# A change to a kernel

A Trainium2 kernel in Tile for eight cores. Each change is traced through the code before it is run; then its result is given, and at the end why.

## The inputs

From the reference program:

~~~python
kernel_name = 'mk_seq_preln_d1_jaxref_r8_b6d8a0'
~~~

The reference program's inputs, by name, type and shape, before any split over the cores:

~~~text
L0_attn_x: bfloat16 [16, 512, 128]
L0_attn_wq: bfloat16 [128, 128]
L0_attn_wk: bfloat16 [128, 128]
L0_attn_wv: bfloat16 [128, 128]
L0_attn_wo: bfloat16 [128, 128]
L0_ffn_wqkv: bfloat16 [2, 128, 1536]
L0_ffn_q_scale: bfloat16 [2, 64]
L0_ffn_k_scale: bfloat16 [2, 64]
L0_ffn_wo: bfloat16 [2, 512, 128]
L0_ffn_ln_g: bfloat16 [2, 128]
L0_ffn_ln_b: bfloat16 [2, 128]
L0_ffn_w1: bfloat16 [2, 128, 682]
L0_ffn_b1: bfloat16 [2, 682]
L0_ffn_w2: bfloat16 [2, 341, 128]
L0_ffn_b2: bfloat16 [2, 128]
~~~

## The kernel

This version passes the check below. Parts that the changes do not touch are left out, as marked.

~~~python
import math
from contextlib import ExitStack
import numpy as np
import ml_dtypes
import concourse.tile as tile
from concourse import bass, mybir
from concourse.libnrt import PhysicalAddress, logical_to_physical_core_id
from concourse.kernels.custom_comms.operand import get_peer_info
BF = mybir.dt.bfloat16
F32 = mybir.dt.float32
I32 = mybir.dt.int32
ACTF = mybir.ActivationFunctionType
ALU = mybir.AluOpType
NB, S, D, HS = 2, 512, 128, 256
HID = 341
RG = [list(range(8))]
CH = ((0, 128), (128, 128), (256, 85))
FILL = 0.65
class _Base:
    def __init__(self, pool, shape, dt, name, tag, bufs, psum):
        self.pool, self.shape, self.dt, self.name = pool, list(shape), dt, name
        self.tag, self.bufs, self.psum = tag, bufs, psum
        self.real = None
        self.acc = []
        self.n = 0
        self.slot = None
        self.end = 0.0
        self.lastpe = None
class _V:
    def __init__(self, base, chain=(), shape=None, box=None):
        self.base, self.chain = base, chain
        self.shape = list(base.shape) if shape is None else shape
        self.box = box
# ... lines 34 to 47 left out
    def _full(self):
        return self.box if self.box is not None else [(0, d) for d in self.base.shape]
    def rearrange(self, pat, **kw):
        def parse(t):
            out, cur = [], None
            for w in t.replace("(", " ( ").replace(")", " ) ").split():
                if w == "(":
                    cur = []
                elif w == ")":
                    out.append(cur)
                    cur = None
                elif cur is not None:
                    cur.append(w)
                else:
                    out.append([w])
            return out
        lhs, rhs = (parse(t) for t in pat.split("->"))
        sz = dict(kw)
        for g, d in zip(lhs, self.shape):
            p = 1
            un = None
            for w in g:
                if w in sz:
                    p *= sz[w]
                else:
                    un = w
            if un is not None:
                sz[un] = d // p
        shape = []
        for g in rhs:
            p = 1
            for w in g:
                p *= sz[w]
            shape.append(p)
        return _V(self.base, self.chain + (("r", pat, kw),), shape, self._full())
    def unsqueeze(self, i):
        s = list(self.shape)
        s.insert(i, 1)
        return _V(self.base, self.chain + (("u", i),), s, self._full())
    def to_broadcast(self, shape):
        return _V(self.base, self.chain + (("b", list(shape)),), list(shape), self._full())
    def bitcast(self, dt):
        return _V(self.base, self.chain + (("c", dt),), self.shape, self._full())
    def get(self):
        b = self.base
        if b.real is None:
            kw = {"tag": b.tag} if b.tag else {}
            b.real = b.pool.tile(b.shape, b.dt, name=b.name, bufs=b.bufs, **kw)
        ap = b.real
        for c in self.chain:
            if c[0] == "g":
                ap = ap[c[1]]
            elif c[0] == "r":
                ap = ap.rearrange(c[1], **c[2])
            elif c[0] == "u":
                ap = ap.unsqueeze(c[1])
            elif c[0] == "b":
                ap = ap.to_broadcast(c[1])
            else:
                ap = ap.bitcast(c[1])
        return ap
# ... lines 109 to 111 left out
    def __init__(self, rec, pool, bufs, psum=False):
        self.rec, self.pool, self.bufs, self.psum = rec, pool, bufs, psum
    def tile(self, shape, dt, name=None, tag="", bufs=None):
        return _V(_Base(self.pool, shape, dt, name, tag, bufs or self.bufs, self.psum))
def _hit(a, b):
    return all(x[0] < y[1] and y[0] < x[1] for x, y in zip(a, b))
def _free(v):
    n = 1
    for d in v.shape[1:]:
        n *= d
    return n
class _Eng:
    def __init__(self, rec, name, real):
        self.rec, self.name, self.real = rec, name, real
    def __getattr__(self, meth):
        def call(*args, **kw):
            return self.rec.add(self.name, getattr(self.real, meth), meth, args, kw)
        return call
class _Macro:
    def __init__(self, rec, cost, lat):
        self.rec, self.c = rec, (cost, lat)
    def __enter__(self):
        self.rec.mac = [None, self.c]
    def __exit__(self, *a):
        self.rec.mac = None
        return False
class Recorder:
    def __init__(self, nc):
        self.nc = nc
        self.ops = []
        for n, e in (("tensor", nc.tensor), ("vector", nc.vector), ("scalar", nc.scalar), ("gpsimd", nc.gpsimd), ("sync", nc.sync)):
            setattr(self, n, _Eng(self, n, e))
        self.grp = None
        self.bonus = 0.0
        self.mac = None
    def cost(self, eng, meth, out, ins, kw):
# ... lines 148 to 161 left out
        if eng == "vector":
            fast = all(v.base.dt == BF for v in ins + [out]) and (meth == "tensor_copy" or not any(v.base.psum for v in ins))
            fast = fast and meth in ("tensor_copy", "tensor_tensor", "tensor_scalar")
            return n / 960.0 * (0.5 if fast else 1.0) + 0.07, 0.12
        if eng == "gpsimd":
            if meth == "memset":
                return 0.1 + n / 2000.0, 0.15
# ... lines 169 to 173 left out
        return 0.1, 0.1
    def add(self, eng, real, meth, args, kw, reads=(), writes=(), cost=None):
        out = kw.get("out", args[0] if args else None)
        vs = [a for a in list(args) + list(kw.values()) if isinstance(a, _V)]
# ... lines 178 to 228 left out
        def fn():
            g = lambda a: a.get() if isinstance(a, _V) else a
            return real(*[g(a) for a in args], **{k: g(a) for k, a in kw.items()})
# ... lines 232 to 239 left out
    def flex(self, choices, *args, **kw):
# ... lines 241 to 243 left out
        def square(out, x, _, op):
            return self.scalar.real.activation(out, x, ACTF.Square)
        def rows(out, x, r, op):
            for c in range(4):
                self.scalar.real.activation(out[:, c], x[:, c], ACTF.Copy, scale=r[:, c, 0:1])
        own = {"square": square, "rows": rows}
        g = lambda a: a.get() if isinstance(a, _V) else a
        for e, m in choices:
# ... lines 252 to 254 left out
            if o is None:
                o = self.add(e, r, m, args, kw)
                alts[e] = (cost, lat, o.fn)
            else:
# ... lines 259 to 262 left out
    def macro(self, cost, lat=0.2):
        return _Macro(self, cost, lat)
    def call(self, eng, fn, reads=(), writes=(), cost=(0.2, 2.0), after=()):
        o = self.add(eng, lambda: fn(), "call", (), {}, reads, writes, cost)
        for a in after:
            o.preds.setdefault(a.idx, 0)
        return o
    def claim(self, o, *views):
        for v in views:
            if v.base not in o.bases:
                o.bases.append(v.base)
                v.base.n += 1
# ... lines 275 to 288 left out
    def issue(self, preload, fill):
# ... lines 290 to 315 left out
        for o in ops:
            if o.table == "gelu":
                gl[o.grp] = gl.get(o.grp, 0) + 1
        t_eng = {e: 0.0 for e in ("tensor", "vector", "scalar", "gpsimd", "sync")}
        ready = {e: [] for e in t_eng}
        def push(o):
            for e in (o.alts or (o.eng,)):
                ready[e].append(o)
        def backlog(e, o, t):
            return sum(p.cost for p in ready[e] if p is not o and not p.alts and p.ready <= t + 0.3 and p.pri + p.bonus > o.pri + o.bonus)
        for o in ops:
            if o.npred == 0:
# ... lines 328 to 411 left out
def input_shard_spec():
    return {"L0_attn_x": (("core_a", "core_b", "hbm"), None, None)}
def _tables():
# ... lines 415 to 452 left out
    def dup(a):
        a = np.concatenate([a, a], axis=1).T
        return np.concatenate([a, a], axis=0)
# ... lines 456 to 461 left out
    mq[:] = np.tile(m.T, (2, 1))
# ... lines 463 to 479 left out
def _exact(tc, ins, cst_d, off, tabs, fin, scr):
    nc = tc.nc
    P = 128
    with ExitStack() as es:
        cp = es.enter_context(tc.sbuf_pool(name="xc", bufs=1))
        wk = es.enter_context(tc.sbuf_pool(name="xw", bufs=2))
        ps_s = es.enter_context(tc.psum_pool(name="xs", bufs=2))
        ps_m = es.enter_context(tc.psum_pool(name="xm", bufs=3))
        ps_a = es.enter_context(tc.psum_pool(name="xa", bufs=1))
        def pm(shape=(P, 512), dt=F32):
            return ps_m.tile(list(shape), dt, name="xpm", tag="pm")
        C = {}
        for n in tabs:
            C[n] = cp.tile([P, tabs[n].shape[1]], BF, name="x_" + n)
            nc.sync.dma_start(out=C[n][:], in_=cst_d[:, off[n]:off[n] + tabs[n].shape[1]])
        I = C["ident"][:]
        x_sb = cp.tile([P, NB * 4, D], BF, name="xx_sb")
        nc.sync.dma_start(out=x_sb[:], in_=ins["L0_attn_x"].rearrange("b (t p) d -> p (b t) d", p=P))
        w1a = cp.tile([P, 4, D], BF, name="xw1a")
        for i, n in enumerate(("wq", "wk", "wv", "wo")):
            nc.sync.dma_start(out=w1a[:, i, :], in_=ins["L0_attn_" + n][:, :])
        wqkv = cp.tile([P, 2, 1536], BF, name="xwqkv")
        nc.sync.dma_start(out=wqkv[:], in_=ins["L0_ffn_wqkv"].rearrange("l d n -> d l n"))
        wo2 = cp.tile([P, 2, 4, D], BF, name="xwo2")
        nc.sync.dma_start(out=wo2[:].rearrange("p l g n -> p (l g) n"), in_=ins["L0_ffn_wo"].rearrange("l (g p) n -> p (l g) n", p=P))
        w1r = cp.tile([P, 2, 2 * HID], BF, name="xw1r")
        nc.sync.dma_start(out=w1r[:], in_=ins["L0_ffn_w1"].rearrange("l d n -> d l n"))
        w2 = cp.tile([P, 2, 3, D], BF, name="xw2")
# ... lines 508 to 512 left out
        rows = cp.tile([1, 2, 512 + 2 * HID], BF, name="xrows")
# ... lines 514 to 518 left out
        one = cp.tile([1, 1], BF, name="xone")
        nc.vector.memset(one[:], 1.0)
        eps = cp.tile([P, 1], F32, name="xeps")
        nc.vector.memset(eps[:], 1e-5)
        wT = {}
        for i, n in enumerate(("q", "k")):
            pt = pm()
            nc.tensor.matmul(pt[:], lhsT=w1a[:, i, :], rhs=C["perm" + n][:], start=True, stop=True)
            wT[n] = cp.tile([P, 512], BF, name="xwT" + n)
            nc.vector.tensor_copy(wT[n][:], pt[:])
        wvo = cp.tile([P, 2, D], BF, name="xwvo")
# ... lines 530 to 533 left out
        def rsqrt(dst, src, tmp, bias):
            nc.scalar.activation(tmp, src, ACTF.Ln, bias=bias)
            nc.scalar.activation(dst, tmp, ACTF.Exp, scale=-0.5)
        def ln_tok(src, dst):
            st = wk.tile([P, 4, 6], F32, name="xst")
            mv = wk.tile([P, 4, 2], F32, name="xmv")
            for t in range(4):
                nc.vector.bn_stats(out=st[:, t, :], in_=src[:, t, :])
            for t in range(4):
                nc.vector.bn_aggr(out=mv[:, t, :], in_=st[:, t, :])
            rs = wk.tile([P, 4, 2], F32, name="xrs")
            rsqrt(rs[:, :, 1], mv[:, :, 1], rs[:, :, 0], eps[:])
            for t in range(4):
                nc.vector.tensor_scalar(dst[:, t, :], src[:, t, :], mv[:, t, 0:1], rs[:, t, 1:2],
                                        op0=ALU.subtract, op1=ALU.mult)
        def transpose4(src, pt):
            for t in range(4):
                nc.tensor.transpose(pt[:, t * P:(t + 1) * P], src[:, t, :], I)
        x1 = cp.tile([P, NB * 4, D], F32, name="xx1")
        xf = cp.tile([P, NB * 4, D], F32, name="xxf")
        def softmax(ss, pr, n, sc, scale):
            mx = wk.tile([P, n], F32, name=f"xmx{n}")
            nc.vector.tensor_reduce(mx[:], ss, axis=mybir.AxisListType.X, op=ALU.max)
            nc.vector.tensor_tensor(ss, ss, mx[:].unsqueeze(2).to_broadcast([P, n, sc]), op=ALU.subtract)
            nc.scalar.activation(pr, ss, ACTF.Exp, scale=scale)
        def attn1(b):
            xs = x_sb[:, 4 * b:4 * b + 4, :]
            xn = wk.tile([P, 4, D], BF, name="xxn")
# ... lines 562 to 564 left out
            xnT = wk.tile([P, S], BF, name="xxnT")
            nc.vector.tensor_copy(xnT[:], pt[:])
            v = wk.tile([P, 4, 16, 9], BF, name="xv")
# ... lines 568 to 572 left out
            merged = wk.tile([P, 4, D], BF, name="xmerged")
            for g in range(4):
                qk = {}
                for n in ("q", "k"):
                    pt = pm()
                    nc.tensor.matmul(pt[:], lhsT=wT[n][:, g * P:(g + 1) * P], rhs=xnT[:], start=True, stop=True)
                    qk[n] = wk.tile([P, S], BF, name="xqk" + n)
                    nc.vector.tensor_tensor(qk[n][:], pt[:], C["tab" + n][:], op=ALU.mult)
                av = ps_a.tile([P, 4, 4, 9], F32, name="xav", tag="pa")
                for jp in range(2):
                    for qt in range(4):
                        w = (qt + 1) * P
                        sc = ps_s.tile([P, 2, 512], F32, name="xsc", tag="sc")
# ... lines 586 to 588 left out
                        ss = wk.tile([P, 2, 512], F32, name="xss")
                        nc.vector.tensor_copy(ss[:, :, 0:w], sc[:, :, 0:w])
                        dg = ss[:, :, w - P:w]
                        nc.gpsimd.affine_select(out=dg, in_=dg, pattern=[[0, 2], [-1, P]], compare_op=ALU.is_ge,
                                                fill=-1e30, base=0, channel_multiplier=1)
                        pr = wk.tile([P, 2, 512], BF, name="xpr")
# ... lines 595 to 599 left out
                        pT = wk.tile([P, 2, 4, P], BF, name="xpT")
# ... lines 601 to 605 left out
                rl = wk.tile([P, 4, 4], F32, name="xrl")
                nc.vector.reciprocal(rl[:], av[:, :, :, 8])
                nc.vector.tensor_tensor(
                    merged[:, :, 32 * g:32 * g + 32].rearrange("p t (h d) -> p t h d", d=8), av[:, :, :, 0:8],
                    rl[:].unsqueeze(3).to_broadcast([P, 4, 4, 8]), op=ALU.mult)
            pt = pm(dt=BF)
            transpose4(merged, pt)
            mT = wk.tile([P, S], BF, name="xmT")
# ... lines 614 to 617 left out
            xb = x1[:, 4 * b:4 * b + 4, :]
            nc.vector.tensor_tensor(xb, py[:], xs, op=ALU.add)
            ln_tok(xb, xf[:, 4 * b:4 * b + 4, :])
        def prep(l):
            w = {}
            pc = pm((P, 16))
            r = rows
            for i, o in enumerate((0, 128, 256, 384)):
                nc.tensor.matmul(pc[:, i:i + 1], lhsT=r[:, l, o:o + P], rhs=one[:], start=True, stop=True)
            col = cp.tile([P, 16], F32, name=f"xcol{l}")
            nc.vector.tensor_copy(col[:, 0:4], pc[:, 0:4])
            lb = cp.tile([P, 1], BF, name=f"xlb{l}")
            nc.vector.tensor_copy(lb[:], pc[:, 3:4])
            for part in range(2):
                for i, (a, n) in enumerate(CH):
                    ci = 4 + part * 3 + i
                    cs = part * HID + a
                    nc.tensor.matmul(pc[0:n, ci:ci + 1], lhsT=r[:, l, 512 + cs:512 + cs + n], rhs=one[:], start=True, stop=False)
                    nc.tensor.matmul(pc[0:n, ci:ci + 1], lhsT=w1r[:, l, cs:cs + n], rhs=lb[:], start=False, stop=True)
                    nc.vector.tensor_copy(col[0:n, ci:ci + 1], pc[0:n, ci:ci + 1])
            w["col"] = col
            w["w1"] = cp.tile([P, 2 * HID], BF, name=f"xw1g{l}")
            nc.vector.tensor_scalar(w["w1"][:], w1r[:, l, :], col[:, 2:3], None, op0=ALU.mult)
            for n, ci in (("cq", 0), ("sq", 0), ("ck", 1), ("sk", 1)):
                w[n] = cp.tile([P, S], BF, name=f"x{n}{l}")
                nc.vector.tensor_scalar(w[n][:], C[n][:], col[:, ci:ci + 1], None, op0=ALU.mult)
            return w
        def to_T(b):
            xbf = wk.tile([P, 4, D], BF, name="xxbf")
            nc.gpsimd.tensor_copy(xbf[:], xf[:, 4 * b:4 * b + 4, :])
            pt = pm(dt=BF)
            transpose4(xbf, pt)
            hT = wk.tile([P, S], BF, name="xhT")
            nc.vector.memset(hT[64:128, 0:1], 0.0)
            nc.vector.tensor_copy(hT[0:64, :], pt[0:64, :])
            nc.vector.tensor_copy(hT[64:128, 1:S], pt[64:128, 0:S - 1])
            return hT
        kT = cp.tile([P, 4, 64 + S], BF, name="xkT")
        nc.vector.memset(kT[:, :, 0:64], 0.0)
        vo = cp.tile([P, 4, 8, 65], BF, name="xvo")
        nc.vector.memset(vo[:, :, :, 64:65], 1.0)
        ve = cp.tile([P, 4, 8, 65], BF, name="xve")
        nc.vector.memset(ve[0:64, 0, :, :], 0.0)
        hid = cp.tile([P, 3, S], BF, name="xhid")
        nc.vector.memset(hid[64:128, 2, :], 0.0)
        nc.vector.memset(hid[96:97, 2, :], 1.0)
        def attn2(b, l, w):
            hT = to_T(b)
            qkA = wk.tile([P, 8, S], BF, name="xqkA")
# ... lines 667 to 672 left out
            qT = wk.tile([P, 4, S], BF, name="xqT")
            for i in range(8):
# ... lines 675 to 677 left out
                sqt = wk.tile([P, S], BF, name="xsqt")
# ... lines 679 to 681 left out
                rn = wk.tile([P, S], F32, name="xrn")
                nc.vector.tensor_scalar(rn[:], pn[:], 1e-24, None, op0=ALU.max)
                nc.scalar.activation(rn[:], rn[:], ACTF.Ln)
                rb = wk.tile([P, S], BF, name="xrb")
                nc.scalar.activation(rb[:], rn[:], ACTF.Exp, scale=-0.5)
                ct, st = (w["cq"], w["sq"]) if i < 4 else (w["ck"], w["sk"])
                t1 = wk.tile([P, S], BF, name="xt1")
                t2 = wk.tile([P, S], BF, name="xt2")
# ... lines 690 to 696 left out
            on = wk.tile([P, 4, 8, 64], BF, name="xon")
            for hd in range(8):
                g, i = divmod(hd, 2)
                r = slice(64 * i, 64 * i + 64)
                sc = ps_s.tile([P, 4, P], F32, name="xsc2", tag="sc")
# ... lines 702 to 706 left out
                ss = wk.tile([P, 4, P], F32, name="xss2")
                nc.vector.tensor_tensor(ss[:], sc[:], C["maskq"][:].unsqueeze(1).to_broadcast([P, 4, P]), op=ALU.add)
                nc.vector.memset(ss[0:64, 0, 0:64], -1e30)
                pr = wk.tile([P, 4, P], BF, name="xpr2")
# ... lines 711 to 714 left out
                p2 = wk.tile([P, 4, P], BF, name="xp2")
# ... lines 716 to 722 left out
                rl = wk.tile([P, 4], F32, name="xrl2")
                nc.vector.reciprocal(rl[:], po[:, :, 64])
                nc.vector.tensor_tensor(on[:, :, hd, :], po[:, :, 0:64], rl[:].unsqueeze(2).to_broadcast([P, 4, 64]), op=ALU.mult)
            oT = wk.tile([P, 4, S], BF, name="xoT")
            for g in range(4):
# ... lines 728 to 735 left out
            xb = xf[:, 4 * b:4 * b + 4, :]
            nc.vector.tensor_tensor(xb, py[:], xb, op=ALU.add)
        def mlp(b, l, w):
            hT = to_T(b)
            hc = pm()
            nc.tensor.matmul(hc[:], lhsT=C["cmat"][:], rhs=hT[:], start=True, stop=True)
            hs = wk.tile([P, S], BF, name="xhs")
            nc.scalar.activation(hs[:], hc[:], ACTF.Square)
            vr = ps_a.tile([P, 4], F32, name="xvr", tag="pa")
            for t in range(4):
                nc.tensor.matmul(vr[:, t:t + 1], lhsT=hs[:, t * P:(t + 1) * P], rhs=C["inv128"][:], start=True, stop=True)
            r0 = wk.tile([P, 4], F32, name="xr0")
            rb4 = wk.tile([P, 4], BF, name="xrb4")
            rsqrt(rb4[:], vr[:], r0[:], eps[:])
            pb = pm((P, 4, P))
            for t in range(4):
                nc.tensor.matmul(pb[:, t, :], lhsT=rb4[:, t:t + 1].to_broadcast([P, P]), rhs=I, start=True, stop=True)
            rb = wk.tile([P, S], BF, name="xrbm")
            nc.scalar.copy(rb[:], pb[:].rearrange("p t q -> p (t q)"))
            hn = wk.tile([P, S], BF, name="xhn")
            nc.vector.tensor_tensor(hn[:], hc[:], rb[:], op=ALU.mult)
            col = w["col"]
            for i, (a, n) in enumerate(CH):
                pg = pm()
                nc.tensor.matmul(pg[0:n, :], lhsT=w["w1"][:, HID + a:HID + a + n], rhs=hn[:], start=True, stop=True)
                gl = wk.tile([P, S], BF, name="xgl")
                nc.scalar.activation(gl[0:n, :], pg[0:n, :], ACTF.Gelu, bias=col[0:n, 7 + i:8 + i])
                pa = pm()
                nc.tensor.matmul(pa[0:n, :], lhsT=w["w1"][:, a:a + n], rhs=hn[:], start=True, stop=True)
                nc.vector.scalar_tensor_tensor(hid[0:n, i, :], pa[0:n, :], col[0:n, 4 + i:5 + i], gl[0:n, :], op0=ALU.add, op1=ALU.mult)
            py = pm((P, 4, D))
            for t in range(4):
                for i, k in enumerate((128, 128, 97)):
                    nc.tensor.matmul(py[:, t, :], lhsT=hid[0:k, i, t * P:(t + 1) * P], rhs=w2[0:k, l, i, :], start=(i == 0), stop=(i == 2))
            xb = xf[:, 4 * b:4 * b + 4, :]
            nc.vector.tensor_tensor(xb, py[:], xb, op=ALU.add)
        attn1(0)
        lw = [prep(0), prep(1)]
        attn1(1)
        for b in range(NB):
            for l in range(2):
                attn2(b, l, lw[l])
                mlp(b, l, lw[l])
            y = wk.tile([P, 4, D], BF, name="xy")
            nc.vector.tensor_tensor(y[:], xf[:, 4 * b:4 * b + 4, :], x1[:, 4 * b:4 * b + 4, :], op=ALU.add)
            nc.sync.dma_start(out=scr[b].rearrange("(t p) d -> p t d", p=P), in_=y[:])
            for h in range(2):
                nc.sync.dma_start(out=fin[:, h, b], in_=scr[b, h * HS:(h + 1) * HS, :].rearrange("(p t) d -> p t d", t=2))
def kernel(tc, ins, outs):
    rnc = tc.nc
    nc = Recorder(rnc)
    out = outs[0]
    P = 128
    tabs = _tables()
    names = list(tabs)
    off = {}
    o = 0
    for n in names:
        off[n] = o
        o += tabs[n].shape[1]
    packed = np.concatenate([tabs[n] for n in names], axis=1)
    cst_d = rnc.inline_tensor(packed, name="cst_pack")
    EXPSET = "natural_log_exp_and_others"
    es0 = ExitStack()
    op = es0.enter_context(tc.sbuf_pool(name="outer", bufs=1))
    opr = _Pool(nc, op, 1, False)
    fin_t = opr.tile([P, 2, NB, 2, D], BF, name="fin")
    good_t = opr.tile([1, 1], I32, name="good")
    every = op.tile([P, 8, 2 * NB * 2 * D], BF, name="every")
    es1 = ExitStack()
    cc = es1.enter_context(tc.collective(replica_groups=RG, shared_outs=[every[:]], sems=3))
    with ExitStack() as es:
        cp = _Pool(nc, es.enter_context(tc.sbuf_pool(name="consts", bufs=1)), 1, False)
        wk = _Pool(nc, es.enter_context(tc.sbuf_pool(name="work", bufs=2)), 2, False)
        fw = _Pool(nc, es.enter_context(tc.sbuf_pool(name="fw", bufs=3)), 3, False)
        a1p = _Pool(nc, es.enter_context(tc.sbuf_pool(name="a1p", bufs=2)), 2, False)
        sm = _Pool(nc, es.enter_context(tc.sbuf_pool(name="sm", bufs=4)), 4, False)
        ps_s = _Pool(nc, es.enter_context(tc.psum_pool(name="ps_s", bufs=1)), 1, True)
        ps_m = _Pool(nc, es.enter_context(tc.psum_pool(name="ps_m", bufs=5)), 5, True)
        ps_a = _Pool(nc, es.enter_context(tc.psum_pool(name="ps_a", bufs=1)), 1, True)
        def pm(shape=(P, 512), dt=F32):
            return ps_m.tile(list(shape), dt, name="pm", tag="pm")
        def ps1(shape=(P, 512), dt=F32):
            return ps_m.tile(list(shape), dt, name="pm", tag="pm")
        def ph(shape):
            return ps_s.tile(list(shape), F32, name="ph", tag="ph")
        x_sb = cp.tile([P, NB, 4, D], BF, name="x_sb")
        xin = ins["L0_attn_x"].rearrange("b (t p) d -> p b t d", p=P)
        C = {}
        grp = (("ident", "cmat", "inv128", "sel"), ("permq", "permk"), ("tabq", "tabk"), ("mask2", "id64", "rot", "esel"), ("cq", "ck", "sq", "sk"))
        hold = (cp, fw, fw, cp, fw)
        def cload(eng, gi):
            a = off[grp[gi][0]]
            e = off[grp[gi][-1]] + tabs[grp[gi][-1]].shape[1]
            kw = {} if hold[gi] is cp else {"tag": "big", "bufs": 8}
            t = hold[gi].tile([P, e - a], BF, name=f"cst{gi}", **kw)
            for n in grp[gi]:
                C[n] = t[:, off[n] - a:off[n] - a + tabs[n].shape[1]]
            eng.dma_start(out=t[:], in_=cst_d[:, a:e])
            return t
        w1a = cp.tile([P, 4, D], BF, name="w1a")
        nc.sync.dma_start(out=x_sb[:, 0], in_=xin[:, 0])
        cload(nc.sync, 0)
        for i, n in enumerate(("wq", "wk")):
            nc.sync.dma_start(out=w1a[:, i, :], in_=ins["L0_attn_" + n][:, :])
        cload(nc.sync, 1)
        for i, n in enumerate(("wv", "wo")):
            nc.sync.dma_start(out=w1a[:, 2 + i, :], in_=ins["L0_attn_" + n][:, :])
        tab1 = cload(nc.sync, 2)
        nc.sync.dma_start(out=x_sb[:, 1], in_=xin[:, 1])
        rows = cp.tile([20, P], BF, name="rows")
        nc.gpsimd.memset(rows[:], 0.0)
        for i, (n, a, e, c) in enumerate((("q_scale", 0, 64, 0), ("q_scale", 0, 64, 64), ("k_scale", 0, 64, 0), ("k_scale", 0, 64, 64),
                                          ("ln_g", 0, P, 0), ("ln_b", 0, P, 0))):
            k = (0, 0, 1, 1, 2, 3)[i]
            nc.sync.dma_start(out=rows[2 * k:2 * k + 2, c:c + e - a], in_=ins["L0_ffn_" + n][:, a:e])
        for part in range(2):
            for i, (a, n) in enumerate(CH):
                k = 4 + 3 * part + i
                nc.sync.dma_start(out=rows[2 * k:2 * k + 2, 0:n], in_=ins["L0_ffn_b1"][:, part * HID + a:part * HID + a + n])
        wqkv = cp.tile([P, 2, 1536], BF, name="wqkv")
        w1r = fw.tile([P, 2, 2 * HID], BF, name="w1r", tag="big", bufs=8)
        wo2 = cp.tile([P, 2, 4, D], BF, name="wo2")
        w2 = cp.tile([P, 2, 3, D], BF, name="w2")
# ... lines 860 to 863 left out
        nc.sync.dma_start(out=w1r[:], in_=ins["L0_ffn_w1"].rearrange("l d n -> d l n"))
        nc.gpsimd.memset(w2[:, :, 2, :], 0.0)
        for l in range(2):
            nc.sync.dma_start(out=w2[:, l, 0:2, :], in_=ins["L0_ffn_w2"][l, 0:256, :].rearrange("(g p) n -> p g n", p=P))
# ... lines 868 to 870 left out
        one = cp.tile([1, 1], BF, name="one")
        nc.vector.memset(one[:], 1.0)
        eps5 = cp.tile([P, 1], F32, name="eps5")
        nc.vector.memset(eps5[:], 1e-5)
        x1T = [cp.tile([P, NB, HS], F32, name=f"x1T{h}") for h in range(2)]
        xfT = [cp.tile([P, NB, HS], F32, name=f"xfT{h}") for h in range(2)]
        kTs, vos, ves, rnTs = {}, {}, {}, {}
        for b in range(NB):
            rnTs[b] = cp.tile([P, HS], BF, name=f"rnT{b}")
            nc.gpsimd.memset(rnTs[b][:], 0.0)
            for l in range(2):
                kTs[b, l] = cp.tile([P, 4, 64 + S], BF, name=f"kT{b}{l}")
                nc.gpsimd.memset(kTs[b, l][:, :, 0:64], 0.0)
                vos[b, l] = cp.tile([P, 4, 8, 65], BF, name=f"vo{b}{l}")
                nc.gpsimd.memset(vos[b, l][:, :, :, 64:65], 1.0)
                ves[b, l] = cp.tile([P, 4, 8, 65], BF, name=f"ve{b}{l}")
                nc.gpsimd.memset(ves[b, l][0:64, 0, :, :], 0.0)
        hids = []
        if True:
            hid = cp.tile([P, 3, S], BF, name="hid")
            nc.gpsimd.memset(hid[64:128, 2, :], 0.0)
            nc.gpsimd.memset(hid[96:97, 2, :], 1.0)
            hids += [hid, hid]
        carry = [cp.tile([P, NB, 1], BF, name=f"carry{s}") for s in range(4)]
        id32 = cp.tile([P, P], F32, name="id32")
        nc.gpsimd.tensor_copy(id32[:], C["ident"])
        F2, EV, EV2 = (("vector", "tensor_tensor"), ("gpsimd", "tensor_tensor")), (("scalar", "copy"), ("vector", "tensor_copy")), (("vector", "tensor_copy"), ("scalar", "copy"))
        CP3 = (("vector", "tensor_copy"), ("scalar", "copy"), ("gpsimd", "tensor_copy"))
        wT = {}
        for i, n in enumerate(("q", "k")):
            pt = ps1()
            nc.tensor.matmul(pt[:], lhsT=w1a[:, i, :], rhs=C["perm" + n], start=True, stop=True)
            wT[n] = fw.tile([P, 512], BF, name="wT" + n, tag="rb")
            nc.flex(EV, wT[n][:], pt[:])
        wvo = cp.tile([P, 2, D], BF, name="wvo")
        pt = ps1((P, 2, D))
        for i in range(2):
            nc.tensor.matmul(pt[:, i, :], lhsT=w1a[:, 2 + i, :], rhs=C["ident"], start=True, stop=True)
        nc.flex(EV, wvo[:], pt[:])
        EXPSET_ = "natural_log_exp_and_others"
        def rsq(dst, src, eps, n):
            ln = sm.tile([P, n], F32, name="ln")
            nc.scalar.activation(ln[:], src, ACTF.Ln, bias=eps)
            nc.scalar.activation(dst, ln[:], ACTF.Exp, scale=-0.5)
        RL = cp.tile([P, 256], F32, name="RL")
        def check_rows():
            ext = sm.tile([P, 2], F32, name="ext")
            nc.vector.tensor_reduce(ext[:, 0:1], RL[:], axis=mybir.AxisListType.X, op=ALU.max)
            nc.vector.tensor_reduce(ext[:, 1:2], RL[:], axis=mybir.AxisListType.X, op=ALU.min)
            okb = sm.tile([P, 2], BF, name="okb")
            nc.vector.tensor_scalar(okb[:, 0:1], ext[:, 0:1], 1e20, None, op0=ALU.is_le)
            nc.vector.tensor_scalar(okb[:, 1:2], ext[:, 1:2], 1e-20, None, op0=ALU.is_ge)
            pc = pm((1, 1))
            nc.tensor.matmul(pc[:], lhsT=okb[:, 0:1], rhs=okb[:, 1:2], start=True, stop=True)
            nc.vector.tensor_copy(good_t[:], pc[:])
        A1 = {}
        def proj1(b):
            xs = x_sb[:, b]
            st = sm.tile([P, 4, 6], F32, name="st")
            mv = sm.tile([P, 4, 2], F32, name="mv")
            for t in range(4):
                nc.vector.bn_stats(out=st[:, t, :], in_=xs[:, t, :])
            for t in range(4):
                nc.vector.bn_aggr(out=mv[:, t, :], in_=st[:, t, :])
            rs = sm.tile([P, 4], F32, name="rs")
            rsq(rs[:], mv[:, :, 1], eps5[:], 4)
            xn = a1p.tile([P, 4, D], BF, name="xn")
            for t in range(4):
                nc.vector.tensor_scalar(xn[:, t, :], xs[:, t, :], mv[:, t, 0:1], rs[:, t:t + 1],
                                        op0=ALU.subtract, op1=ALU.mult)
            pt = ps1(dt=BF)
            for t in range(4):
                nc.tensor.transpose(pt[:, t * P:(t + 1) * P], xn[:, t, :], C["ident"])
            xnT = a1p.tile([P, S], BF, name="xnT")
            nc.flex(EV2, xnT[:], pt[:])
            v = cp.tile([P, 4, 16, 9], BF, name=f"v{b}")
            nc.gpsimd.memset(v[:, :, :, 8:9], 1.0)
            qk = [fw.tile([P, 2, 2, S], BF, name=f"qk{b}{i}", tag="big", bufs=8) for i in range(2)]
            A1[b] = (qk, v)
            def qkp(g):
                for i, n in enumerate(("q", "k")):
                    pt = (ps1, pm)[i]()
                    nc.tensor.matmul(pt[:], lhsT=wT[n][:, g * P:(g + 1) * P], rhs=xnT[:], start=True, stop=True)
                    nc.vector.tensor_tensor(qk[g // 2][:, g % 2, i], pt[:], C["tab" + n], op=ALU.mult)
            qkp(0)
            pv = ps1((P, 4, D))
            for t in range(4):
                nc.tensor.matmul(pv[:, t, :], lhsT=xnT[:, t * P:(t + 1) * P], rhs=wvo[:, 0, :], start=True, stop=True)
            nc.flex(EV2, v[:, :, :, 0:8], pv[:].rearrange("p t (h d) -> p t h d", d=8))
            for g in range(1, 4):
                qkp(g)
        def attn1(b, h):
            qk, v = A1[b]
            av = ps_a.tile([P, 2, 16, 9], F32, name="av", tag="pa")
            units = (((0, 256), (1, 128)),) if h == 0 else (((0, 256), (1, 256)), ((2, 256), (3, 128)))
            def avs(g, js, where):
                for i, j in enumerate(js):
                    hd = 4 * g + j
                    with nc.macro(0.06 + 0.025 * (6 if h == 0 else 14) / 2):
                        for q2 in range(2):
                            qt = 2 * h + q2
                            for kt in range(qt + 1):
                                pr, pi, w = where[i, kt]
                                c0 = w - HS + q2 * P
                                nc.tensor.matmul(av[:, q2, hd, :], lhsT=pr[:, pi + c0:pi + c0 + P], rhs=v[:, kt, hd, :],
                                                 start=(kt == 0), stop=(kt == qt))
            pend = []
            for g in range(4):
                for jp in range(2):
                    js = (2 * jp, 2 * jp + 1)
                    where = {}
                    for parts in units:
                        tot = sum(w for _, w in parts)
                        scs = [pm((P, 2 * HS)) for _ in js]
                        with nc.macro(tot / 1900.0 + 0.08):
                            o = 0
                            for kt, w in parts:
# ... lines 988 to 992 left out
                        for i, j in enumerate(js):
                            pr = a1p.tile([P, 2 * HS], BF, name=f"pr{b}", bufs=5)
# ... lines 995 to 999 left out
                            if parts[0][0] == 2 * h:
                                dg = pr[:, 0:2 * HS].rearrange("p (k w) -> p k w", k=2)[:, :, 0:P]
                                nc.gpsimd.affine_select(out=dg, in_=dg, pattern=[[0, 2], [1, P]], compare_op=ALU.is_ge,
                                                        fill=0.0, base=0, channel_multiplier=-1)
                    pend.append((g, js, where))
# ... lines 1005 to 1009 left out
            merged = a1p.tile([P, 2, 16, 8], BF, name="merged")
            nc.vector.reciprocal(rl, av[:, :, :, 8])
            nc.vector.tensor_tensor(merged[:], av[:, :, :, 0:8], rl.unsqueeze(3).to_broadcast([P, 2, 16, 8]), op=ALU.mult)
            pt = ps1((P, HS), BF)
            for t in range(2):
                nc.tensor.transpose(pt[:, t * P:(t + 1) * P], merged[:, t].rearrange("p h d -> p (h d)"), C["ident"])
            mT = a1p.tile([P, HS], BF, name="mT")
# ... lines 1017 to 1022 left out
        def lnT(src, dst):
            hc = ph((P, NB, HS))
            nc.tensor.matmul(hc[:], lhsT=C["cmat"], rhs=src, start=True, stop=True)
            hs = wk.tile([P, S], BF, name="hs")
# ... lines 1027 to 1030 left out
            rb4 = sm.tile([P, 4], BF, name="rb4")
            rsq(rb4[:], vr[:], eps5[:], 4)
            pb = pm((P, 4, P))
            for t in range(4):
                nc.tensor.matmul(pb[:, t, :], lhsT=rb4[:, t:t + 1].to_broadcast([P, P]), rhs=C["ident"], start=True, stop=True)
            rb = wk.tile([P, NB, HS], BF, name="rbm")
            nc.scalar.copy(rb[:], pb[:].rearrange("p (b t) q -> p b (t q)", b=NB))
            nc.vector.tensor_tensor(dst, hc[:], rb[:], op=ALU.mult)
        HT = {}
        last_act = [None]
        fins = {}
        def ln2(h):
            x1b = wk.tile([P, NB, HS], BF, name="x1b", tag="gl", bufs=3)
            nc.flex(CP3, x1b[:], x1T[h][:])
            lnT(x1b[:], xfT[h][:])
            HT[h, 0] = to_h(h, 0)
        lw = [None, None]
        cols = cp.tile([P, 20], F32, name="cols")
        lbs = cp.tile([P, 2], BF, name="lbs")
        b1c = cp.tile([P, 2, 6], F32, name="b1c")
        def prep(l):
            w = {}
            if l == 0:
                pc = pm((P, 20), BF)
                nc.tensor.transpose(pc[:], rows[:], C["ident"][0:20, 0:20])
                nc.vector.tensor_copy(cols[:], pc[:])
                nc.vector.tensor_copy(lbs[:], pc[:, 6:8])
            col = cols[:].rearrange("p (k l) -> p l k", l=2)[:, l, :]
            pb = pm((P, 6))
# ... lines 1060 to 1064 left out
            for ci in range(6):
                n = CH[ci % 3][1]
                nc.vector.tensor_tensor(b1c[0:n, l, ci:ci + 1], pb[0:n, ci:ci + 1], col[0:n, 4 + ci:5 + ci], op=ALU.add)
            w["w1"] = cp.tile([P, 2 * HID], BF, name=f"w1g{l}")
            nc.vector.tensor_scalar(w["w1"][:], w1r[:, l, :], col[:, 2:3], None, op0=ALU.mult)
            w["c"] = cp.tile([P, 2, S], BF, name=f"tc{l}")
            w["s"] = cp.tile([P, 2, S], BF, name=f"ts{l}")
# ... lines 1072 to 1075 left out
        def to_h(h, s):
            hT = wk.tile([P, NB, HS + 2], BF, name=f"hT{h}")
            if h == 0:
                nc.gpsimd.memset(hT[64:128, :, 0:1], 0.0)
            else:
                nc.gpsimd.tensor_copy(hT[64:128, :, 0:1], carry[s][64:128])
            nc.flex(CP3, hT[64:128, :, 1:HS + 1], xfT[h][64:128])
            nc.flex(CP3, hT[0:64, :, 0:HS], xfT[h][0:64])
            if h == 0:
                nc.gpsimd.tensor_copy(carry[s][64:128], hT[64:128, :, HS:HS + 1])
            return hT
        def attn2(b, h, l):
# ... lines 1088 to 1091 left out
            qkA = fw.tile([P, 2, 2, 2, HS], BF, name="qkA", tag="big", bufs=8)
            tq = fw.tile([P, 2, 2, 2, HS], BF, name="tq", tag="big", bufs=8)
            ss = ph((P, 2, 16))
            t1s, t2s = [], []
            for gp in range(2):
# ... lines 1097 to 1104 left out
                nc.flex(F2 + (("scalar", "square"),), sqt, qkA[:, gp], qkA[:, gp], op=ALU.mult)
                with nc.macro(0.25):
                    for a, j, t in [(a, j, t) for a in range(2) for j in range(2) for t in range(2)]:
                            ci = 8 * a + 4 * gp + 2 * j
                            nc.tensor.matmul(ss[:, t, ci:ci + 2], lhsT=sqt[:, a, j, t * P:(t + 1) * P], rhs=C["sel"], start=True, stop=True)
            yb = sm.tile([P, 32], BF, name="yb")
            lnt = sm.tile([P, 32], F32, name="lnt")
            nc.vector.tensor_scalar(lnt[:], ss[:].rearrange("p t c -> p (t c)"), 1e-24, None, op0=ALU.max)
            for gp in range(2):
                t1 = tq[:, gp]
                nc.flex(F2, t1, qkA[:, gp], w["c"][:, :, hsl].unsqueeze(2).to_broadcast([P, 2, 2, HS]), op=ALU.mult)
                t1s.append(t1)
            rsq(yb[:], lnt[:], 0.0, 32)
# ... lines 1118 to 1121 left out
            for gp in range(2):
                t2 = qkA[:, gp]
                nc.flex(F2, t2, qkA[:, gp], w["s"][:, :, hsl].unsqueeze(2).to_broadcast([P, 2, 2, HS]), op=ALU.mult)
                t2s.append(t2)
            pvs = []
# ... lines 1127 to 1136 left out
            qT = fw.tile([P, 4, HS], BF, name="qT")
            on = fw.tile([P, 2, 8, 64], BF, name="on")
            for gp in range(2):
                rb = fw.tile([P, 2, 2, HS], BF, name="rb", tag="rb")
# ... lines 1141 to 1153 left out
            for gp in range(2):
                p2 = fw.tile([P, 2, 2, 4, 64], BF, name="p2")
                scs = [pm((P, 2, 4, 64)) for _ in range(2)]
                with nc.macro(0.6):
                    for i in range(2):
                        nc.tensor.matmul(scs[i][:].rearrange("p j w q -> p (j w) q"), lhsT=C["mask2"][64 * i:64 * i + 64],
                                         rhs=C["id64"][64 * i:64 * i + 64].unsqueeze(1).to_broadcast([64, 8, 64]), start=True, stop=False)
                    for j in range(2):
                        g = 2 * gp + j
# ... lines 1163 to 1170 left out
                for m2 in range(2):
                    m = 2 * h + m2
                    po = pm((P, 4, 65))
                    with nc.macro(0.32):
                        for j, i, par in [(j, i, par) for j in range(2) for i in range(2) for par in range(2)]:
                                vv = (vo if par else ve)[:, m, 4 * gp + 2 * j + i, :]
# ... lines 1177 to 1181 left out
                    nc.flex((("vector", "tensor_tensor"), ("scalar", "rows")), on[:, m2, 4 * gp:4 * gp + 4, :], po[:, :, 0:64],
                            rl.unsqueeze(2).to_broadcast([P, 4, 64]), op=ALU.mult)
            oT = fw.tile([P, 4, HS], BF, name="oT")
            pt = pm((P, 4, HS), BF)
# ... lines 1186 to 1190 left out
            for g in range(4):
                nc.tensor.matmul(py[:], lhsT=wo2[:, l, g, :], rhs=oT[:, g, :], start=(g == 0), stop=(g == 3))
            nc.vector.tensor_tensor(xfT[h][:, b, :], py[:], xfT[h][:, b, :], op=ALU.add)
        def mlp(h, l):
            w = lw[l]
            hid = hids[h]
            hT = to_h(h, 2 * l + 1)
            hn_ = wk.tile([P, NB, HS], BF, name="hn")
            lnT(hT[:, :, 0:HS], hn_[:])
            hn = hn_[:].rearrange("p b t -> p (b t)")
            if l == 1:
                xx = x1T[h]
                nc.gpsimd.tensor_tensor(xx[:], xfT[h][:], x1T[h][:], op=ALU.add)
            nc.grp = (h, l)
            gls, pgs, mms = [], [], []
# ... lines 1206 to 1209 left out
            for i, (a, n) in enumerate(CH):
                gl = wk.tile([P, S], BF, name="gl", tag="gl", bufs=3)
# ... lines 1212 to 1216 left out
            for i, (a, n) in enumerate(CH):
                gl = gls[i]
                pa = pm()
                nc.tensor.matmul(pa[0:n, :], lhsT=w["w1"][:, a:a + n], rhs=hn, start=True, stop=True)
                nc.vector.scalar_tensor_tensor(hid[0:n, i, :], pa[0:n, :], b1c[0:n, l, i:i + 1], gl[0:n, :], op0=ALU.add, op1=ALU.mult)
            if l == 0:
                py = pm((P, NB, HS))
                for i, k in enumerate((128, 128, 97)):
                    nc.tensor.matmul(py[:], lhsT=w2[0:k, l, i, :], rhs=hid[0:k, i, :], start=(i == 0), stop=(i == 2))
                nc.vector.tensor_tensor(xfT[h][:], py[:], xfT[h][:], op=ALU.add)
                HT[h, 1] = to_h(h, 2)
            else:
                py = pm((P, NB, 2, D))
                for b in range(NB):
                    for t in range(2):
                        c0 = b * HS
# ... lines 1233 to 1236 left out
        BONUS = {"attn1(0,0)": 183.8, "attn1(1,0)": 186.7, "proj1(0)": -148.0, "proj1(1)": 222.1, "prep(0)": 8.2, "prep(1)": 148.2, "attn1(0,1)": 106.3, "attn1(1,1)": 26.7, "ln2(0)": 392.4, "attn2(0,0,0)": 82.3, "attn2(1,0,0)": 91.1, "mlp(0,0)": 31.1, "mlp(1,0)": -308.9, "attn2(0,1,0)": 487.9, "ln2(1)": 25.1, "mlp(1,1)": 110.6, "attn2(0,0,1)": -189.3, "attn2(1,0,1)": 11.8, "attn2(1,1,0)": 10.0, "attn2(0,1,1)": -0.1, "attn2(1,1,1)": -0.5, "mlp(0,1)": 18.3}
        nc.bonus = BONUS.get('proj1(0)', 0.0)
        proj1(0)
        nc.bonus = BONUS.get('proj1(1)', 0.0)
        proj1(1)
        nc.bonus = BONUS.get('prep(0)', 0.0)
        prep(0)
        nc.bonus = BONUS.get('prep(1)', 0.0)
        prep(1)
        nc.bonus = BONUS.get('attn1(0,0)', 0.0)
        attn1(0, 0)
        nc.bonus = BONUS.get('attn1(1,0)', 0.0)
        attn1(1, 0)
        nc.bonus = BONUS.get('ln2(0)', 0.0)
        ln2(0)
        nc.bonus = BONUS.get('attn2(0,0,0)', 0.0)
        attn2(0, 0, 0)
        nc.bonus = BONUS.get('attn2(1,0,0)', 0.0)
        attn2(1, 0, 0)
        nc.bonus = BONUS.get('mlp(0,0)', 0.0)
        mlp(0, 0)
        nc.bonus = BONUS.get('attn1(0,1)', 0.0)
        attn1(0, 1)
        nc.bonus = BONUS.get('attn1(1,1)', 0.0)
        attn1(1, 1)
        nc.bonus = BONUS.get('ln2(1)', 0.0)
        ln2(1)
        nc.bonus = BONUS.get('attn2(0,0,1)', 0.0)
        attn2(0, 0, 1)
        nc.bonus = BONUS.get('attn2(1,0,1)', 0.0)
        attn2(1, 0, 1)
        nc.bonus = BONUS.get('attn2(0,1,0)', 0.0)
        attn2(0, 1, 0)
        nc.bonus = BONUS.get('attn2(1,1,0)', 0.0)
        attn2(1, 1, 0)
        nc.bonus = BONUS.get('mlp(0,1)', 0.0)
        mlp(0, 1)
        nc.bonus = BONUS.get('mlp(1,0)', 0.0)
        mlp(1, 0)
        nc.bonus = BONUS.get('attn2(0,1,1)', 0.0)
        attn2(0, 1, 1)
        nc.bonus = BONUS.get('attn2(1,1,1)', 0.0)
        attn2(1, 1, 1)
        nc.bonus = BONUS.get('mlp(1,1)', 0.0)
        mlp(1, 1)
        nc.bonus = 0.0
        check_rows()
        sets = {"exp": EXPSET, "gelu": "gelu_and_others"}
        sets = {"exp": EXPSET, "gelu": "gelu_and_others"}
        with tc.manual_schedule():
            rnc.scalar.preload_act_table_set(EXPSET)
            warm = cp.pool.tile([P, 512], BF, name="warm")
            rnc.gpsimd.memset(warm[:], 0.0)
            wps = ps_s.pool.tile([P, 512], F32, name="wps", tag="wps", bufs=1)
            def keep_warm():
                rnc.tensor.matmul(wps[:], lhsT=warm[:, 0:P], rhs=warm[:], start=True, stop=True)
            nc.issue(lambda t: rnc.scalar.preload_act_table_set(sets[t]), keep_warm)
    fin = fin_t.get()
    scr = rnc.dram_tensor("scr", [NB, S, D], BF)
    ov = out.rearrange("(r b) (h p t) d -> h b p r (t d)", b=NB, h=2, t=2)
    ev = every[:].rearrange("p r (h b f) -> h b p r f", h=2, b=NB)
    half = NB * 2 * D
    def peers(arm):
        rank, node = arm.logical % 8, arm.node_id_4
        return rank, [PhysicalAddress.from_phys(logical_to_physical_core_id(arm.logical - rank + r, node), node_id=node) for r in range(8)]
    def to_zero(arm, rank, pas, h0, n, sem):
        cc.remote_dma(every[:, rank, h0 * half:(h0 + n) * half], fin[:, h0:h0 + n].rearrange("p h b t d -> p (h b t d)"),
                      remote_sem=cc.sems[sem], pid=pas[0].pnc, routing_id=pas[0].rid,
                      dma_engine_mask=get_peer_info(arm.pa, pas[0]).peer_dma_mask)
    def bits(a, b):
        return bin(get_peer_info(a, b).peer_dma_mask).count("1")
    for arm in tc.SwitchCoreId([mybir.EngineType.Pool], n=256):
        rank, pas = peers(arm)
        if rank:
            to_zero(arm, rank, pas, 0, 1, 0)
        else:
            cc.wait_entry_barrier(synchronizes=[every[:]])
            cc.wait_inc(cc.sems[0], sum(bits(pas[r], pas[0]) for r in range(1, 8)), acquire=[every[:, 1:8]])
            for r in range(1, 8):
                cc.remote_sem_update(cc.sems[2], pid=pas[r].pnc, routing_id=pas[r].rid,
                                     dma_engine_mask=get_peer_info(arm.pa, pas[r]).peer_dma_mask, release=[every[:, 1:8]])
    good = rnc.values_load(good_t.get()[0:1, 0:1], min_val=0, max_val=P)
    with tc.If(good < P) as bad:
        _exact(tc, ins, cst_d, off, tabs, fin, scr)
        for arm in tc.SwitchCoreId([mybir.EngineType.Pool], n=256):
            rank, pas = peers(arm)
            if rank:
                cc.wait_inc(cc.sems[2], bits(pas[0], arm.pa), acquire=[every[:], fin[:]], block_collective=True)
                to_zero(arm, rank, pas, 0, 2, 1)
    with bad.Else():
        for arm in tc.SwitchCoreId([mybir.EngineType.Pool], n=256):
            rank, pas = peers(arm)
            if rank:
                cc.rebase()
                to_zero(arm, rank, pas, 1, 1, 1)
                cc.wait_inc(cc.sems[2], bits(pas[0], arm.pa), acquire=[every[:]], block_collective=True)
    for arm in tc.SwitchCoreId([mybir.EngineType.Pool, mybir.EngineType.SP, mybir.EngineType.Activation], n=256):
        rank, pas = peers(arm)
        if rank == 0:
            for h in range(2):
                rnc.sync.dma_start(out=ov[h, :, :, 0].rearrange("b p f -> p b f"), in_=fin[:, h].rearrange("p b t d -> p b (t d)"))
            cc.wait_inc(cc.sems[1], sum(bits(pas[r], pas[0]) for r in range(1, 8)), acquire=[every[:, 1:8]])
            for h in range(2):
                for b in range(NB):
                    (rnc.sync, rnc.scalar)[b].dma_start(out=ov[h, b][:, 1:8], in_=ev[h, b][:, 1:8])
    es1.close()
    es0.close()
~~~

## The check

Each version is built for the chip and then run in the instruction-level simulator with its race detector on. The run must end, and the outputs must be finite and agree with the reference within bounds. A version can fail by a data race, a semaphore race, a deadlock, NaN or inf, wrong values, a read of memory that it has not written, or a refusal by the build. The simulator fills memory that was never written with NaN and refuses most reads of bytes that still belong to an earlier tile. Tile gives a tile its slot at its first write; tiles of one tag take their slots in the order in which the code first writes them, while other ready work may be reordered; a deadlock over slots is found when the kernel is built. The race detector takes semaphore waits and drains, with what follows from them, as order. Queue order serves between TensorE's matmuls and transposes, except in the row-tile case below; on another engine it does not order a compute instruction's write after an earlier compute instruction's read, whatever the distance. It also counts as data races, when nothing orders them, two engines on one PSUM bank and 32-partition quadrant, reads included; two matmuls from different row tiles of one tiling mode into one bank and quadrant; and two Pool instructions in which different Q7 cores both read or both write the same 16 partitions, the cores being counted from each operand's start partition. A wait on an engine's compute instruction covers its earlier compute instructions. Most reads of SBUF or PSUM bytes last written under another tensor's name are refused, padding included.

## Change 1, to the kernel above

~~~diff
--- before.py
+++ after.py
@@ -800,10 +800,12 @@
     op = es0.enter_context(tc.sbuf_pool(name="outer", bufs=1))
     opr = _Pool(nc, op, 1, False)
     fin_t = opr.tile([P, 2, NB, 2, D], BF, name="fin")
-    good_t = opr.tile([1, 1], I32, name="good")
+    good_t = opr.tile([P, 1], I32, name="good")
     every = op.tile([P, 8, 2 * NB * 2 * D], BF, name="every")
+    flags = op.tile([P, 8], I32, name="flags")
+    votes = op.tile([1, 8], I32, name="votes")
     es1 = ExitStack()
-    cc = es1.enter_context(tc.collective(replica_groups=RG, shared_outs=[every[:]], sems=3))
+    cc = es1.enter_context(tc.collective(replica_groups=RG, shared_outs=[every[:], flags[:]], sems=4))
     with ExitStack() as es:
         cp = _Pool(nc, es.enter_context(tc.sbuf_pool(name="consts", bufs=1)), 1, False)
         wk = _Pool(nc, es.enter_context(tc.sbuf_pool(name="work", bufs=2)), 2, False)
@@ -920,8 +922,8 @@
             okb = sm.tile([P, 2], BF, name="okb")
             nc.vector.tensor_scalar(okb[:, 0:1], ext[:, 0:1], 1e20, None, op0=ALU.is_le)
             nc.vector.tensor_scalar(okb[:, 1:2], ext[:, 1:2], 1e-20, None, op0=ALU.is_ge)
-            pc = pm((1, 1))
-            nc.tensor.matmul(pc[:], lhsT=okb[:, 0:1], rhs=okb[:, 1:2], start=True, stop=True)
+            pc = pm((P, 1))
+            nc.tensor.matmul(pc[:], lhsT=okb[:, 0:1].to_broadcast([P, P]), rhs=okb[:, 1:2], start=True, stop=True)
             nc.vector.tensor_copy(good_t[:], pc[:])
         A1 = {}
         def proj1(b):
@@ -1283,6 +1285,7 @@
         check_rows()
         sets = {"exp": EXPSET, "gelu": "gelu_and_others"}
         sets = {"exp": EXPSET, "gelu": "gelu_and_others"}
+        rnc.gpsimd.memset(votes[:], 0)
         with tc.manual_schedule():
             rnc.scalar.preload_act_table_set(EXPSET)
             warm = cp.pool.tile([P, 512], BF, name="warm")
@@ -1315,6 +1318,17 @@
             for r in range(1, 8):
                 cc.remote_sem_update(cc.sems[2], pid=pas[r].pnc, routing_id=pas[r].rid,
                                      dma_engine_mask=get_peer_info(arm.pa, pas[r]).peer_dma_mask, release=[every[:, 1:8]])
+    for arm in tc.SwitchCoreId([mybir.EngineType.Pool], n=256):
+        rank, pas = peers(arm)
+        if rank:
+            cc.remote_dma(flags[:, rank:rank + 1], good_t.get()[:], remote_sem=cc.sems[3], pid=pas[0].pnc, routing_id=pas[0].rid,
+                          dma_engine_mask=get_peer_info(arm.pa, pas[0]).peer_dma_mask)
+        else:
+            cc.wait_inc(cc.sems[3], sum(bits(pas[r], pas[0]) for r in range(1, 8)), acquire=[flags[:, 1:8]])
+            rnc.gpsimd.tensor_copy(votes[:, 0:1], good_t.get()[0:1])
+            rnc.gpsimd.tensor_copy(votes[:, 1:8], flags[0:1, 1:8])
+            for k in (4, 2, 1):
+                rnc.gpsimd.tensor_tensor(votes[:, 0:k], votes[:, 0:k], votes[:, k:2 * k], op=ALU.add)
     good = rnc.values_load(good_t.get()[0:1, 0:1], min_val=0, max_val=P)
     with tc.If(good < P) as bad:
         _exact(tc, ins, cst_d, off, tabs, fin, scr)
@@ -1330,14 +1344,25 @@
                 cc.rebase()
                 to_zero(arm, rank, pas, 1, 1, 1)
                 cc.wait_inc(cc.sems[2], bits(pas[0], arm.pa), acquire=[every[:]], block_collective=True)
-    for arm in tc.SwitchCoreId([mybir.EngineType.Pool, mybir.EngineType.SP, mybir.EngineType.Activation], n=256):
+    every_good = rnc.values_load(votes[0:1, 0:1], min_val=0, max_val=8 * P)
+    def store(h):
+        for b in range(NB):
+            (rnc.sync, rnc.scalar)[b].dma_start(out=ov[h, b][:, 1:8], in_=ev[h, b][:, 1:8])
+    IO = [mybir.EngineType.Pool, mybir.EngineType.SP, mybir.EngineType.Activation]
+    with tc.If(every_good >= 8 * P):
+        for arm in tc.SwitchCoreId(IO, n=256):
+            if arm.logical % 8 == 0:
+                store(0)
+    for arm in tc.SwitchCoreId(IO, n=256):
         rank, pas = peers(arm)
         if rank == 0:
             for h in range(2):
                 rnc.sync.dma_start(out=ov[h, :, :, 0].rearrange("b p f -> p b f"), in_=fin[:, h].rearrange("p b t d -> p b (t d)"))
             cc.wait_inc(cc.sems[1], sum(bits(pas[r], pas[0]) for r in range(1, 8)), acquire=[every[:, 1:8]])
-            for h in range(2):
-                for b in range(NB):
-                    (rnc.sync, rnc.scalar)[b].dma_start(out=ov[h, b][:, 1:8], in_=ev[h, b][:, 1:8])
+            store(1)
+    with tc.If(every_good < 8 * P):
+        for arm in tc.SwitchCoreId(IO, n=256):
+            if arm.logical % 8 == 0:
+                store(0)
     es1.close()
     es0.close()
~~~

### Trace

1. Hunks in the diff's order.
 - `good_t` grows from [1, 1] to [P, 1]. `flags` [P, 8] I32 and `votes` [1, 8] I32 are new in pool `op`. `shared_outs` gains `flags[:]`, and `sems` goes from 3 to 4.
 - `check_rows`: `pc` is (P, 1), and lhsT is `okb[:, 0:1].to_broadcast([P, P])`.
 - A Pool memset of `votes` is added before `manual_schedule`.
 - A second Pool `SwitchCoreId` is added. Peers send their flag with sems[3]; rank 0 waits, copies and adds.
 - The tail: `every_good` is loaded from `votes`. Half 0 is stored either in an early `If` or in a late one, and half 1 is stored in between.

2. The matmul in `check_rows`. K = 128, M = 128 through a step-0 broadcast, N = 1. The output is [128, 1] fp32, 4 bytes of one bank in a tile of tag "pm". `lnT` prints the same operand form: `lhsT=rb4[:, t:t + 1].to_broadcast([P, P])`, also a bf16 `_V` from `sm`. Every output row m is the sum over k of ok_max[k]·ok_min[k], so a good core gets 128.0 in all 128 rows. `nc.vector.tensor_copy(good_t[:], pc[:])` turns that into int32 128 in 128 rows. The old reader `good_t.get()[0:1, 0:1]` still sees 128 and the test `good < P` keeps its meaning. Both columns of `okb` are written over all partitions beforehand.

3. Space. `good_t` is still 4 bytes per partition. `flags` and `votes` are 32 bytes per partition each. The growth is too small to matter.

4. Who writes `votes` before it is read? `rnc.gpsimd.memset(votes[:], 0)` runs on every core and writes all 32 bytes on partition 0. On rank 0, `votes[:, 0:1]` then comes from `good_t` and `votes[:, 1:8]` from `flags[0:1, 1:8]`. Column 0 of `flags` is never written, and the slice 1:8 never reads it. Peers keep zeros and load 0.

5. The reduction by hand on rank 0, starting from eight values of 128. k = 4: columns 0..3 become 256. k = 2: columns 0..1 become 512. k = 1: column 0 becomes 1024 = 8·P. The result is within `max_val=8 * P` and is exact in fp32 as well as in integers. In each add the output equals the first input and is disjoint from the second (0:4 against 4:8, then 0:2 against 2:4, then 0:1 against 1:2).

6. Are consecutive Pool instructions ordered here? The Trainium skill's GPSIMD page warns that program order does not order different Q7 cores. All these operands start at partition 0 and have one row, so core 0 serves each of them. Tile also emits waits for the read-after-write pairs. All operands lie in SBUF, which Pool may access.

7. sems[3]. Peers 1..7 each issue one `remote_dma(flags[:, rank:rank + 1], good_t...)` with `dma_engine_mask=get_peer_info(arm.pa, pas[0]).peer_dma_mask`. Rank 0 waits for `sum(bits(pas[r], pas[0]) for r in range(1, 8))`, the same mask taken from the same side, as sems[0] already does. sems[3] has one wait and one increment per peer transfer, so no other increments can meet that wait. Columns 1..7 are distinct: peer r writes 4 bytes per partition at byte 4r.

8. Could those 4-byte writes damage each other? The skill's DMA page says transfers below 512 B make SDMA read-modify-write, which it gives as a line-rate condition; adjacent columns come from different cores. The accesses the kernel names are byte-disjoint, so no two named accesses overlap. What silicon does with neighbouring columns is not decided by the printed lines.

9. Does the entry barrier cover `flags`? It reads `synchronizes=[every[:]]` and omits `flags`. Rank 0 makes no local access to `flags` before `acquire=[flags[:, 1:8]]`, and `op` is the outermost pool with `flags` live throughout. So there is no earlier local access that a peer's write could overtake. Whether the builder wants every shared output named there is not printed.

10. Can the waits form a cycle? A peer sends half 0 (sems[0]), then its flag (sems[3]), enters the `If`, sends half 1 (sems[1]) and waits on sems[2]. Rank 0 waits on sems[0], sends sems[2], waits on sems[3], votes, and later waits on sems[1]. The flag's data needs only the peer's own `good_t`. In the bad branch a peer also sends its flag before it waits on sems[2], and rank 0 sends sems[2] before it waits on sems[3]. No cycle exists. `cc.rebase()` stays in front of the half-1 transfer. The new `remote_dma` has no `rebase` before it, and what that call needs is not printed.

11. The early `store(0)`. It reads `every[:, 1:8]` at half 0, elements 0..511 of each row of 1024. In the good case those bytes are written only by `to_zero(arm, rank, pas, 0, 1, 0)`, which sems[0] signals, and rank 0's Pool waited on it with `acquire=[every[:, 1:8]]`. SP and Activation follow that wait through Tile's dependency. They also need `votes`, which Pool writes later. Are half-1 transfers a hazard in flight? They write elements 512..1023 of each row, disjoint from the read.

12. Could a peer rewrite half 0 during the early store? Only the bad branch does so, with `to_zero(arm, rank, pas, 0, 2, 1)`. That peer's flag is then below 128, the sum is below 1024, and the early `If` is skipped. Its store comes after sems[1] in the late `If`. The two conditions are complements of one register, so half 0 is stored exactly once.

13. Is the removed half-0 loop fully replaced? `store(h)` covers b = 0 on sync and b = 1 on scalar. h = 0 runs in one of the two `If`s, and `store(1)` runs after `cc.wait_inc(cc.sems[1], ...)`. Core 0's own rows `ov[h, :, :, 0]` are still stored from `fin`. All of `out` is covered. The acquire on sems[1] after the early reads only delays Pool until those reads are done; they depend on nothing Pool does later.

14. Control flow on peers. `every_good` is 0, so the early `If` is skipped, and the late one runs with arms that are empty for ranks 1..7, as in the old final switch. An `If` around a `SwitchCoreId` already occurs in the `bad` branches. The comparison `>=` is new beside the printed `<`.

15. Weighing. No count, value or order fails on the printed lines. The riskiest new access is the early read of half 0. It is closed by the sems[0] acquire together with the vote that excludes any second write of that half. The remaining doubt is how the collective's builder treats `flags` outside the entry barrier and the `remote_dma` in its own switch without `rebase`. The forecast is a pass.

Verdict before the run: it passes the check (chance of passing: 66 in 100).

### Result

The version passed the check.

## Why change 1 passed

A near version failed with a data race:

~~~text
concourse.bass_interp.WorkerRaceCondition: Worker process crashed during simulation: 1 (exit code 1)
Worker 1 raised bass_rust.RaceCondition: Multi-core race on flags_98: prior op issued by core 0, current op issued by core 3 (detected on core 0)
WRITE(flags_98) without proper synchronization with prior op WRITE(flags_98) which is core 0 Pool instruction #17, but this WRITE is only synchronized with core 0 Pool instructions through #4.
Prior Instruction I-126 :  PL Memset wait:S[DMAHOSTGEN0_88]>=16 out=[dt.int32@flags_98_set:[[8, 128], [1, 8]]] mode=Const constant=0  layer=timed_kernel
[cut]
~~~

From that version to this one:

~~~diff
--- before.py
+++ after.py
@@ -804,4 +804,5 @@
     every = op.tile([P, 8, 2 * NB * 2 * D], BF, name="every")
     flags = op.tile([P, 8], I32, name="flags")
+    votes = op.tile([1, 8], I32, name="votes")
     es1 = ExitStack()
     cc = es1.enter_context(tc.collective(replica_groups=RG, shared_outs=[every[:], flags[:]], sems=4))
@@ -1285,5 +1286,5 @@
         sets = {"exp": EXPSET, "gelu": "gelu_and_others"}
         sets = {"exp": EXPSET, "gelu": "gelu_and_others"}
-        rnc.gpsimd.memset(flags[:], 0)
+        rnc.gpsimd.memset(votes[:], 0)
         with tc.manual_schedule():
             rnc.scalar.preload_act_table_set(EXPSET)
@@ -1325,7 +1326,8 @@
         else:
             cc.wait_inc(cc.sems[3], sum(bits(pas[r], pas[0]) for r in range(1, 8)), acquire=[flags[:, 1:8]])
-            rnc.gpsimd.tensor_copy(flags[0:1, 0:1], good_t.get()[0:1])
+            rnc.gpsimd.tensor_copy(votes[:, 0:1], good_t.get()[0:1])
+            rnc.gpsimd.tensor_copy(votes[:, 1:8], flags[0:1, 1:8])
             for k in (4, 2, 1):
-                rnc.gpsimd.tensor_tensor(flags[0:1, 0:k], flags[0:1, 0:k], flags[0:1, k:2 * k], op=ALU.add)
+                rnc.gpsimd.tensor_tensor(votes[:, 0:k], votes[:, 0:k], votes[:, k:2 * k], op=ALU.add)
     good = rnc.values_load(good_t.get()[0:1, 0:1], min_val=0, max_val=P)
     with tc.If(good < P) as bad:
@@ -1343,5 +1345,5 @@
                 to_zero(arm, rank, pas, 1, 1, 1)
                 cc.wait_inc(cc.sems[2], bits(pas[0], arm.pa), acquire=[every[:]], block_collective=True)
-    every_good = rnc.values_load(flags[0:1, 0:1], min_val=0, max_val=8 * P)
+    every_good = rnc.values_load(votes[0:1, 0:1], min_val=0, max_val=8 * P)
     def store(h):
         for b in range(NB):
~~~

The easiest place to break was the landing buffer for the votes. Peers write `flags[:, rank:rank + 1]` on core 0 by remote DMA, and nothing on the sending side here waits for local work on `flags` that core 0 does after `tc.collective` opens. The sound version therefore gives core 0 no local access to `flags` before `cc.wait_inc(cc.sems[3], ...)` with `acquire=[flags[:, 1:8]]`; its one access is the later read `rnc.gpsimd.tensor_copy(votes[:, 1:8], flags[0:1, 1:8])`. The zeroing that gives peers a defined value goes to `votes`, which no remote core touches: `rnc.gpsimd.memset(votes[:], 0)`.

The near version had `rnc.gpsimd.memset(flags[:], 0)` there. Its message names exactly this pair: core 0's Pool Memset I-126, Pool instruction #17, as prior write of `flags_98`, and a write issued by core 3 that is synchronized only through #4. The rule comes from the message: a remote write needs order after the owner's earlier local write.

Half 0 is safe too. `cc.wait_inc` without `block_collective=True` executes nothing by itself; the early `store(0)` is held because it reads `every`, named in the sems[0] `acquire`. A second write of half 0 comes only from a core whose flag is below 128, which makes the sum less than `8 * P` and skips that store.

The trace in hindsight. The forecast was right. Step 9 decided it: no local access to `flags` precedes the acquire. Step 11 is loose in "rank 0's Pool waited on it": `cc.wait_inc` without `block_collective=True` runs nothing by itself, and later uses of `every`, the early reads among them, wait for the count. Step 13 is false in "only delays Pool until those reads are done": that sems[1] wait likewise holds no engine by itself; later accesses of `every[:, 1:8]` wait. Step 10 reads rank 0's three `cc.wait_inc` lines as waits taken in sequence; the lines themselves hold no engine, but later instructions that use what they acquire wait for the counts, and its conclusion that no cycle exists stands. The sums 256, 512 and 1024 recount correctly. Doubts left open in steps 8, 9 and 10 (neighbouring 4-byte writes, `flags` outside `synchronizes`, no `rebase` before the flag send) are settled for the check by the pass; on a chip, not run.

To carry over. When a change adds a buffer that peers write remotely, list the owner's local writes of it before the acquire, initialising memsets included, and check what orders the peers' writes after them; keep local defaults in a separate tile.
